# A change to a kernel

A Trainium2 kernel in raw Bass. Each change is traced through the code before it is run; then its result is given, and at the end why.

## The inputs

From the reference program:

~~~python
kernel_name = 'mk_adj_ffn_d1_adj_r2_d27da9'
~~~

The reference program's inputs, by name, type and shape:

~~~text
x: float32 [64, 128, 256]
adj: int32 [128, 128]
L0_gnn_W: float32 [256, 128]
L0_gnn_a: float32 [2, 128, 1]
L0_ffn_gate_w: float32 [16, 256]
L0_ffn_expert_bias: float32 [16]
L0_ffn_shared_gate_up: float32 [512, 256]
L0_ffn_shared_down: float32 [256, 256]
L0_ffn_expert_gate_up: float32 [16, 512, 256]
L0_ffn_expert_down: float32 [16, 256, 256]
~~~

## The kernel

This version passes the check below. Parts that the changes do not touch are left out, as marked.

~~~python
from contextlib import ExitStack
import concourse.bass as bass
from concourse import mybir
ALU = mybir.AluOpType
ACT = mybir.ActivationFunctionType
AX_X = mybir.AxisListType.X
F32 = mybir.dt.float32
F32R = mybir.dt.float32r
BF16 = mybir.dt.bfloat16
I32 = mybir.dt.int32
U32 = mybir.dt.uint32
P = 128
TILES = 64
TOKENS = TILES * P
D = 256
KD = D // P
O = 128
FF = 256
KF = FF // P
E = 16
TOP = 3
EPS = 1e-5
SLOPE = 0.2
NEG = -1e9
GS = 4
GROUPS = TILES // GS
REGION = TOKENS + P
TAG, GATE = D, D + E
ROW = D + 2 * E
LIST_ROWS = E * REGION + P
NO_ROW = 4 * TOKENS * TOP
SLOTS = (TOKENS * TOP + E * (P - 1)) // P
SLOTS += -SLOTS % 4
WIDE = 2 * FF
WX = KD * WIDE + KF * D
RING = 4
C_ID, C_LOW = 0, P
C_IOTA = 2 * P
C_BASE = C_IOTA + E
C_TAG = C_BASE + E
# ... lines 41 to 48 stand in the diff
    c = np.zeros((P, C_ALL), np.float32)
    p = np.arange(P)
    c[:, C_ID:C_ID + P] = np.eye(P)
    c[:, C_LOW:C_LOW + P] = p[:, None] < p[None, :]
    c[:, C_IOTA:C_IOTA + E] = np.arange(E)
    c[:, C_BASE:C_BASE + E] = np.arange(E) * REGION
    c[:, C_TAG:C_TAG + GS] = TOP * (P * np.arange(GS)[None, :] + p[:, None]) - 1
# ... lines 56 to 61 stand in the diff
        def sb(name, shape, dt):
            return ctx.enter_context(nc.sbuf_tensor(name, shape, dt))
        def sem(name):
            return ctx.enter_context(nc.semaphore(name))
        def wait(eng, s, value):
            if not (isinstance(value, int) and value <= 0):
                eng.wait_ge(s, value)
        def wait_alone(eng, s, value):
            value = value if isinstance(value, int) else eng.to_reg(value)
            eng.wait_ge(s_const, 16 * CONSTS)
            eng.wait_ge(s, value)
        lists = nc.dram_tensor("lists", [LIST_ROWS, ROW], F32).ap()
        split_w = nc.dram_tensor("split_w", [E, P, 2, WX], F32).ap()
        routed = nc.dram_tensor("routed", [TOKENS * TOP, D], F32).ap()
        routed_t = routed.rearrange("(t p k) d -> t p (k d)", p=P, k=TOP)
        X1 = sb("X1", [P, TILES, D], F32)
        ln2 = sb("ln2", [P, TILES, 2], F32)
        cs = sb("cs", [P, C_ALL], F32)
# ... lines 80 to 86 stand in the diff
        ats = sb("ats", [P, 2], F32)
        gws = sb("gws", [P, KD, E], F32)
        bias_s = sb("bias_s", [P, E], F32)
        adj_i = sb("adj_i", [P, P], I32)
# ... lines 91 to 93 left out
        wst = sb("wst", [P, WX], F32)
# ... lines 95 to 99 left out
        mv2 = sb("mv2", [P, GS, 2], F32)
        nw2 = sb("nw2", [P, 5, GS], F32)
# ... lines 102 to 104 left out
        att = sb("att", [P, GS, P], F32)
# ... lines 106 to 110 left out
        x2 = [sb(f"x2_{i}", [P, GS, ROW], F32) for i in range(2)]
# ... lines 112 to 126 left out
        before = sb("before", [P, 2, E], BF16)
# ... lines 128 to 131 left out
        pos = [sb(f"pos_{i}", [P, GS * TOP], I32) for i in range(2)]
        cnt = sb("cnt", [P, E], F32)
        nti = sb("nti", [P, E], I32)
        ntf = sb("ntf", [P, E], F32)
        cum = sb("cum", [P, E], F32)
# ... lines 137 to 143 stand in the diff
        xTh = sb("xTh", [P, 2, KD, P], F32R)
        xTl = sb("xTl", [P, 2, KD, P], F32R)
        gate = sb("gate", [P, 2, FF], F32)
        hid = sb("hid", [P, 2, FF], F32)
        hTh = sb("hTh", [P, 2, KF, P], F32R)
        hTl = sb("hTl", [P, 2, KF, P], F32R)
        ysb = [sb(f"ysb_{i}", [P, D], F32) for i in range(4)]
        yr = ring[:, 0].rearrange("p h c -> p (h c)").bitcast(F32).rearrange("p (u c) -> p u c", u=4)
# ... lines 152 to 160 stand in the diff
        s_wa = sem("wa_product")
        s_prep = sem("vector_prepared")
        s_win = sem("weights_in")
        s_whi = sem("weights_high")
# ... lines 165 to 168 left out
        s_ex2 = sem("guess2_steps")
        s_xn1 = sem("xn1_ready")
        s_t1 = sem("xn1_transposed")
        s_xnT = sem("xnT_ready")
# ... lines 173 to 184 stand in the diff
        s_ez = sem("exp_logits")
        s_rt = sem("route_steps")
        s_rk = sem("ranks")
        s_pos = sem("position_steps")
        s_scat = [sem(f"scattered{i}") for i in range(2)]
        s_cnt = sem("counts")
        s_tb = sem("table_steps")
        s_rows = sem("table_rows")
        s_pad = [sem(f"padded{i}") for i in range(2)]
        s_xl = [sem(f"list_tile_loaded{i}") for i in range(4)]
        s_w = sem("expert_weights_loaded")
        s_xsh = sem("shared_tile_ready")
        s_tx = sem("tile_transposed")
        s_xh = sem("tile_high")
        s_xlo = sem("tile_low")
        s_gu = sem("gate_up")
        s_sg = sem("gate_ready")
        s_hid = sem("hidden_ready")
        s_th = sem("hidden_transposed")
        s_hh = sem("hidden_high")
        s_hl = sem("hidden_low")
        s_dn = sem("down")
        s_y = sem("result_ready")
        s_dest = sem("dest_ready")
        s_ys = [sem(f"result_scattered{i}") for i in range(4)]
        s_yl = [sem(f"routed_loaded{i}") for i in range(4)]
        s_acc = sem("routed_added")
        s_fin = sem("tile_finished")
        s_store = sem("stored")
# ... lines 214 to 225 stand in the diff
                return None
            return n + lag, (p + lag) % 2, r + (p + lag) // 2
        def stages(eng, *parts):
            def step(n, p, r):
                for lag, part in parts:
                    g = ahead(n, p, r, lag)
                    if g is not None:
                        part(*g)
# ... lines 234 to 242 stand in the diff
                body(j, j % 4, j // 4, j < SLOTS)
            with eng.Fori(SLOTS // 4 + 1, total // 4 - 1) as i:
                for u in range(4):
                    body(4 * i + u, u, i, False)
            for j in range(total - 4, total + 1):
                body(j, j % 4, j // 4, False)
        def kind(j, in_b, lag):
            if not isinstance(j, int):
                return "list" if in_b else "shared"
            return "list" if 0 <= j + lag < SLOTS else "shared" if SLOTS <= j + lag < SLOTS + TILES else None
        block = ctx.enter_context(nc.Block())
        @block.sync
        def _(sp):
            for dst, src in ((cs[:], consts), (wts[:], wt), (ats[:], at), (gws[:], gate_wt), (bias_s[:], bias),
                             (adj_i[:], adj), (wext[:, :, 0:O], w)):
                sp.dma_start(dst, src).then_inc(s_const, 16)
            def load_x(c, p, r):
                wait(sp, s_x[p], 16 * r)
                sp.dma_start(X1[:, bass.ds(4 * c, 4), :], xg[bass.ds(c, 1)].squeeze(0)).then_inc(s_x[p], 16)
            def load_weights(m):
                wait(sp, s_wlo, m)
                sp.dma_start(wst[:], weights[bass.ds(m, 1)].squeeze(0)).then_inc(s_win, 16)
            def store_weights(e, p, r):
                sp.wait_ge(s_whi, e + 2)
                sp.wait_ge(s_wlo, e + 2)
                sp.dma_start(split_w[bass.ds(e, 1)].squeeze(0), ring[:, p].bitcast(F32)).then_inc(s_wout[p], 16)
# ... lines 269 to 278 left out
            sp.wait_ge(s_rows, 1)
            pad = cs[:, C_PAD:C_PAD + ROW]
            sp.dma_start(lists[E * REGION:E * REGION + P, :], pad).then_inc(s_pad[0], 16)
            for e in range(0, E, 2):
                c = sp.value_load(counts_i[0:1, e:e + 1], min_val=0, max_val=TOKENS)
                sp.dma_start(lists[bass.ds(c + e * REGION, P), :], pad).then_inc(s_pad[0], 16)
            sp.wait_ge(s_wout[0], 16 * (E // 2))
            sp.wait_ge(s_wout[1], 16 * (E // 2))
            for e in range(RING - 1):
                wait(sp, s_w, 16 * e)
                sp.dma_start(ring[:, e].bitcast(F32), split_w[e]).then_inc(s_w, 16)
            sp.wait_ge(s_scat[0], 16 * GROUP_SCATTERS * (GROUPS // 2))
            sp.wait_ge(s_scat[1], 16 * GROUP_SCATTERS * (GROUPS // 2))
# ... lines 292 to 298 stand in the diff
                with sp.If(first == 1):
                    e = sp.value_load(table[0:1, 0, bass.ds(j, 1)], min_val=0, max_val=E - RING)
                    sp.wait_ge(s_dn, j)
                    sp.wait_ge(s_w, 16 * (e + RING - 1))
                    sp.dma_start(ring[:, bass.ds((e + RING - 1) % RING, 1)].squeeze(1).bitcast(F32),
                                 split_w[bass.ds(e + RING - 1, 1)].squeeze(0)).then_inc(s_w, 16)
                with sp.Else():
                    pass
            for j in range(3):
# ... lines 308 to 322 stand in the diff
                            sp.wait_ge(s_ys[i], 16 * (SLOTS // 4))
                    wait(sp, s_fin, 2 * (j - SLOTS - 3) - 1)
                    sp.dma_start(yr[:, u], routed_t[bass.ds(j - SLOTS, 1)].squeeze(0)).then_inc(s_yl[u], 16)
                if kind(j, in_b, -4) == "shared":
                    sp.wait_ge(s_fin, 2 * (j - SLOTS - 3))
                    sp.dma_start(out[bass.ds(j - SLOTS - 4, 1)].squeeze(0),
                                 X1[:, bass.ds(j - SLOTS - 4, 1)].squeeze(1)).then_inc(s_store, 16)
            each_tile(sp, step_b)
            for t in range(TILES - 3, TILES):
                sp.wait_ge(s_fin, 2 * t + 2)
                sp.dma_start(out[t], X1[:, t]).then_inc(s_store, 16)
            sp.wait_ge(s_store, 16 * TILES)
        @block.gpsimd
        def _(pool):
            def scatter(a, p, r):
                wait_alone(pool, s_pos, POS_STEPS * a + POS_STEPS)
                for j in range(GS):
                    for k in range(TOP):
                        i = TOP * j + k
                        nc.gpsimd.indirect_dma_start(
                            out=lists, out_offset=bass.IndirectOffsetOnAxis(ap=pos[p][:, i:i + 1], axis=0),
                            in_=x2[p][:, j, :], in_offset=None).then_inc(s_scat[p], 16)
            stages(pool, (0, scatter))
            def take_dest(j, u, r):
                wait_alone(pool, s_xl[u], 16 * r + 16)
                wait(pool, s_ys[u], 16 * r)
                e = pool.value_load(table[0:1, 0, bass.ds(j, 1)], min_val=0, max_val=E - 1)
                nc.gpsimd.tensor_copy(dest[u][:], xs[u][:, bass.ds(e + TAG, 1)])
                nc.gpsimd.tensor_copy(gate_j[u][:], xs[u][:, bass.ds(e + GATE, 1)]).then_inc(s_dest, 1)
            def scatter_y(j, u):
                wait_alone(pool, s_y, j + 1)
                pool.wait_ge(s_dest, j + 1)
# ... lines 355 to 358 left out
            def add_routed(t, u, r0):
                pool.wait_ge(s_yl[u], 16 * r0 + 16)
                for k in range(1, TOP):
                    if k > 1:
                        pool.wait_ge(s_acc, (TOP - 1) * t + k - 1)
                    nc.gpsimd.tensor_tensor(yr[:, u, 0:D], yr[:, u, 0:D], yr[:, u, k * D:(k + 1) * D],
                                            ALU.add).then_inc(s_acc, 1)
            pool.wait_ge(s_rows, 1)
# ... lines 367 to 377 left out
        def _(act):
            nc.scalar.preload_act_table_set("natural_log_exp_and_others")
            act.wait_ge(s_const, 16 * CONSTS)
            def split_high(m, p, r):
                act.wait_ge(s_win, 16 * m + 16)
                if isinstance(m, int) and m == 0:
                    nc.scalar.activation(shared[:, 0], wst[:], ACT.Copy).then_inc(s_whi, 1)
                    return
                wait(act, s_wout[p], 16 * r)
                nc.scalar.activation(ring[:, p, 0], wst[:], ACT.Copy).then_inc(s_whi, 1)
            def guess(steps, ln_steps, count, nw, g):
# ... lines 389 to 391 left out
                nc.scalar.activation(nw[:, 2], nw[:, 1], ACT.Exp, scale=-0.5).then_inc(steps, 1)
            def guess1(g, p, r):
                guess(s_ex1, s_ln1, LN1_STEPS * g + 3, nw1, g)
            def guess2(b, p, r):
                guess(s_ex2, s_x1, X1_STEPS * b + 5, nw2, b)
            def exp_logits(a, p, r):
# ... lines 398 to 403 stand in the diff
                for j in range(GS):
                    last = nc.scalar.activation(prob[:, j], att[:, j], ACT.Exp, bias=nmax[:, j:j + 1],
                                                accum_out=psums[:, j:j + 1])
                last.then_inc(s_exp, 1)
            def norm1(c, p, r):
                act.wait_ge(s_ln1, LN1_STEPS * c + LN1_STEPS)
                wait(act, s_t1, c - 1)
                for j in range(GS):
                    last = nc.scalar.activation(xn1[:, p, j], X1[:, bass.ds(4 * c + j, 1)].squeeze(1), ACT.Identity,
                                                bias=ln1[:, p, j, 1:2], scale=ln1[:, p, j, 0:1])
                last.then_inc(s_xn1, 1)
            def copy_probT(b, p, r):
                act.wait_ge(s_tp, b + 1)
                wait(act, s_out, b)
                nc.scalar.activation(probT[:].rearrange("p j e -> p (j e)"), p_pt[:], ACT.Copy).then_inc(s_pT, 1)
            def copy_xnT(c, p, r):
                act.wait_ge(s_t1, c + 1)
                wait(act, s_h, c)
                nc.scalar.activation(xnT[:, 0], p_t[0][:], ACT.Copy)
                nc.scalar.activation(xnT[:, 1], p_t[1][:], ACT.Copy).then_inc(s_xnT, 1)
            def copy_h(c, p, r):
                act.wait_ge(s_h, c + 1)
                wait(act, s_out, c - 1)
                wait(act, s_x1, X1_STEPS * (c - 2) + 2)
                for i in range(2):
# ... lines 429 to 434 stand in the diff
                nc.scalar.activation(x2T[:, 0], p_t[0][:], ACT.Copy)
                nc.scalar.activation(x2T[:, 1], p_t[1][:], ACT.Copy).then_inc(s_x2T, 1)
# ... lines 437 to 461 stand in the diff
                wait(act, s_ys[u], 16 * r)
                act.wait_ge(s_dest, j + 1)
                nc.scalar.activation(ysb[u][:], p_y[u % 2][:, 0:D], ACT.Copy, scale=gate_j[u][:, 0:1]).then_inc(s_y, 1)
            def norm_shared(j, u):
                t = j - SLOTS
                wait(act, s_tx, j - 3)
                if isinstance(j, int) and j < SLOTS + 4:
                    act.wait_ge(s_dest, j - 3)
                nc.scalar.activation(xs[u][:, 0:D], X1[:, bass.ds(t, 1)].squeeze(1), ACT.Identity,
                                     bias=ln2[:, bass.ds(t, 1), 1], scale=ln2[:, bass.ds(t, 1), 0]).then_inc(s_xsh, 1)
            tile_high(0, 0)
            tile_high(1, 1)
            def step_b(j, u, r, in_b):
# ... lines 475 to 486 left out
        def _(dve):
            dve.wait_ge(s_const, 16 * CONSTS)
            nc.vector.tensor_copy(low_ones[:, 0:P], cs[:, C_LOW:C_LOW + P])
            nc.vector.memset(low_ones[:, P:2 * P], 1.0)
            nc.vector.memset(before[:, 0], 0.0)
            nc.vector.tensor_copy(tagbase[:], cs[:, C_TAG:C_TAG + GS])
            nc.vector.tensor_scalar(mask[:], adj_i[:], -1.0, 1.0, ALU.mult, ALU.add).then_inc(s_prep, 1)
            dve.wait_ge(s_prep, 1)
            nc.vector.tensor_scalar(mask[:], mask[:], NEG, None, ALU.mult).then_inc(s_prep, 1)
            dve.wait_ge(s_wa, 1)
            nc.vector.tensor_copy(wext[:, :, O:O + 2],
                                  p_h[0][:, 0:2 * KD].rearrange("p (k c) -> p k c", k=KD)).then_inc(s_prep, 1)
            def split_low(m, p):
                dve.wait_ge(s_whi, m + 1)
                first = isinstance(m, int) and m == 0
# ... lines 502 to 518 stand in the diff
                at0 = LN1_STEPS * c
                for j in range(GS):
                    last = nc.vector.bn_stats(st[:, j], X1[:, bass.ds(4 * c + j, 1)].squeeze(1))
                last.then_inc(s_ln1, 1)
                wait_alone(dve, s_ln1, at0 + 1)
# ... lines 524 to 526 left out
                dve.wait_ge(s_ln1, at0 + 2)
                nc.vector.tensor_scalar(nw1[:, 0], mv[:, :, 1], EPS, None, ALU.add).then_inc(s_ln1, 1)
            def newton(steps, at0, nw, mean, scale, shift):
                nc.vector.scalar_tensor_tensor(nw[:, 3], nw[:, 0], -0.5, nw[:, 2], ALU.mult, ALU.mult).then_inc(steps, 1)
                dve.wait_ge(steps, at0 + 1)
                nc.vector.tensor_tensor(nw[:, 4], nw[:, 3], nw[:, 2], ALU.mult).then_inc(steps, 1)
                dve.wait_ge(steps, at0 + 2)
                nc.vector.scalar_tensor_tensor(scale, nw[:, 4], 1.5, nw[:, 2], ALU.add, ALU.mult).then_inc(steps, 1)
                dve.wait_ge(steps, at0 + 3)
                nc.vector.scalar_tensor_tensor(shift, mean, -1.0, scale, ALU.mult, ALU.mult).then_inc(steps, 1)
            def newton1(c, p, r):
                dve.wait_ge(s_ex1, 2 * c + 2)
                wait(dve, s_xn1, c - 1)
                newton(s_ln1, LN1_STEPS * c + 3, nw1, mv[:, :, 0], ln1[:, p, :, 0], ln1[:, p, :, 1])
            def add_graph(b, p, r):
                dve.wait_ge(s_out, b + 1)
                at0 = X1_STEPS * b
                nc.vector.reciprocal(rsum[:], psums[:]).then_inc(s_x1, 1)
                dve.wait_ge(s_x1, at0 + 1)
                for j in range(GS):
                    xt = X1[:, bass.ds(4 * b + j, 1), 0:O].squeeze(1)
                    nc.vector.scalar_tensor_tensor(xt, p_o[:, j * O:(j + 1) * O], rsum[:, j:j + 1], xt,
                                                   ALU.mult, ALU.add)
                xh = X1[:, bass.ds(4 * b, GS), O:D]
                nc.vector.tensor_tensor(xh, xh, hsb[:, p, :, 0:O], ALU.add).then_inc(s_x1, 1)
                wait_alone(dve, s_x1, at0 + 2)
                for j in range(GS):
                    last = nc.vector.bn_stats(st2[:, j], X1[:, bass.ds(4 * b + j, 1)].squeeze(1))
                last.then_inc(s_x1, 1)
                wait_alone(dve, s_x1, at0 + 3)
                for j in range(GS):
                    last = nc.vector.bn_aggr(mv2[:, j], st2[:, j])
# ... lines 559 to 576 stand in the diff
                nc.vector.tensor_scalar(aff1[:], ez[:], 1.0, None, ALU.add).then_inc(s_rt, 1)
                dve.wait_ge(s_rt, at0 + 1)
                nc.vector.reciprocal(aff[:], aff1[:]).then_inc(s_rt, 1)
                dve.wait_ge(s_rt, at0 + 2)
                nc.vector.tensor_tensor(score[:], aff[:], bias_s[:].unsqueeze(1).to_broadcast([P, GS, E]),
                                        ALU.add).then_inc(s_rt, 1)
                wait_alone(dve, s_rt, at0 + 3)
# ... lines 584 to 586 left out
                wait_alone(dve, s_rt, at0 + 4)
# ... lines 588 to 590 left out
                dve.wait_ge(s_rt, at0 + 5)
                nc.vector.tensor_copy(topf[:], topi[:, :, 0:TOP]).then_inc(s_rt, 1)
                dve.wait_ge(s_rt, at0 + 6)
# ... lines 594 to 598 left out
                dve.wait_ge(s_rt, at0 + 7)
                with nc.allow_low_precision("zeros and ones"):
                    nc.vector.tensor_reduce(taken[:], onehot[:].rearrange("p j k e -> p j e k"), AX_X,
                                            ALU.add).then_inc(s_rt, 1)
                dve.wait_ge(s_rt, at0 + 8)
                nc.vector.tensor_tensor(sel[:], taken[:], aff[:], ALU.mult)
                nc.vector.scalar_tensor_tensor(tag1[:], onehot[:, :, 2], 2.0, taken[:], ALU.mult,
                                               ALU.add).then_inc(s_rt, 1)
                dve.wait_ge(s_rt, at0 + 9)
                nc.vector.tensor_tensor(tag2[:], tag1[:], onehot[:, :, 1], ALU.add)
                nc.vector.tensor_reduce(den[:, 0], sel[:], AX_X, ALU.add).then_inc(s_rt, 1)
                dve.wait_ge(s_rt, at0 + 10)
                nc.vector.tensor_tensor(x2[p][:, :, TAG:GATE], tag2[:],
                                        tagbase[:].unsqueeze(2).to_broadcast([P, GS, E]), ALU.add)
                nc.vector.tensor_scalar(den[:, 1], den[:, 0], 1e-9, None, ALU.add).then_inc(s_rt, 1)
                dve.wait_ge(s_rt, at0 + 11)
# ... lines 615 to 617 left out
                dve.wait_ge(s_rt, at0 + 12)
                with nc.allow_low_precision("whole numbers up to 64"):
                    nc.vector.tensor_tensor(before[:, 1 - p], before[:, p], newly[:], ALU.add)
                nc.vector.tensor_tensor(x2[p][:, :, GATE:ROW], aff[:], den[:, 2].unsqueeze(2).to_broadcast([P, GS, E]),
                                        ALU.mult).then_inc(s_rt, 1)
            def positions(a, p, r):
                at0 = POS_STEPS * a
                dve.wait_ge(s_rk, a + 1)
                nc.vector.tensor_tensor(rankb[:], p_rk.rearrange("p (j e) -> p j e", j=GS),
                                        cs[:, C_BASE:C_BASE + E].unsqueeze(1).to_broadcast([P, GS, E]),
                                        ALU.add).then_inc(s_pos, 1)
                dve.wait_ge(s_pos, at0 + 1)
                for j in range(GS):
                    last = nc.vector.tensor_tensor(selpos[:, j], onehot[:, j],
                                                   rankb[:, j].unsqueeze(1).to_broadcast([P, TOP, E]), ALU.mult)
                last.then_inc(s_pos, 1)
                dve.wait_ge(s_pos, at0 + 2)
                nc.vector.tensor_reduce(posf[:], selpos[:], AX_X, ALU.add).then_inc(s_pos, 1)
                dve.wait_ge(s_pos, at0 + 3)
                nc.vector.tensor_copy(pos[p][:], posf[:].rearrange("p j k -> p (j k)")).then_inc(s_pos, 1)
# ... lines 638 to 645 stand in the diff
            nc.vector.tensor_scalar(ntf[:], cnt[:], 1.0 / P, (P - 1) / 2 / P, ALU.mult, ALU.add).then_inc(s_tb, 1)
            nc.vector.tensor_copy(counts_i[:], cnt[0:1, :])
            dve.wait_ge(s_tb, 2)
# ... lines 649 to 652 left out
            nc.vector.tensor_tensor_scan(cum[:], cs[:, C_ONE:C_ONE + E], ntf[:], 0.0, ALU.mult, ALU.add)\
                .then_inc(s_tb, 1)
            dve.wait_ge(s_tb, 5)
            jt = cs[:, C_TILE:C_TILE + 2]
# ... lines 657 to 666 stand in the diff
            nc.vector.tensor_tensor(ej[:, 3], jt, ej[:, 1], ALU.is_equal)
            nc.vector.tensor_scalar(ej[:, 4], ej[:, 0], float(REGION), None, ALU.mult)
            nc.vector.tensor_scalar(ej[:, 6], ej[:, 0], float(E - RING), None, ALU.is_le)
            nc.vector.tensor_scalar(tv[:, 0], ej[:, 0], float(E - 1), None, ALU.min).then_inc(s_tb, 1)
            dve.wait_ge(s_tb, 9)
            nc.vector.scalar_tensor_tensor(ej[:, 5], ej[:, 2], float(P), ej[:, 4], ALU.mult, ALU.add)
            nc.vector.tensor_tensor(tv[:, 2], ej[:, 3], ej[:, 6], ALU.mult).then_inc(s_tb, 1)
            dve.wait_ge(s_tb, 10)
# ... lines 675 to 681 stand in the diff
                                        xTh[:, u % 2].rearrange("p k t -> p (k t)").bitcast(F32),
                                        ALU.subtract).then_inc(s_xlo, 1)
            def hidden_low(j, u):
                dve.wait_ge(s_hh, j + 1)
                nc.vector.tensor_tensor(hTl[:, u % 2].rearrange("p k t -> p (k t)"), p_hT[u % 2][:, 0:FF],
                                        hTh[:, u % 2].rearrange("p k t -> p (k t)").bitcast(F32),
# ... lines 688 to 694 stand in the diff
                t = j - SLOTS
                xt = X1[:, bass.ds(t, 1)].squeeze(1)
                dve.wait_ge(s_acc, (TOP - 1) * (t + 1))
                dve.wait_ge(s_xsh, t + 1)
                nc.vector.tensor_tensor(xt, yr[:, u, 0:D], xt, ALU.add).then_inc(s_fin, 1)
                dve.wait_ge(s_fin, 2 * t + 1)
                dve.wait_ge(s_dn, j + 1)
                nc.vector.tensor_tensor(xt, p_y[u % 2][:, 0:D], xt, ALU.add).then_inc(s_fin, 1)
            tile_low(0, 0)
            tile_low(1, 1)
            def step_b(j, u, r, in_b):
                if kind(j, in_b, -1):
# ... lines 707 to 709 left out
                if kind(j, in_b, 2):
                    tile_low(j + 2, (u + 2) % 4)
                if kind(j, in_b, -1) == "shared":
# ... lines 713 to 715 left out
        def _(pe):
            pe.wait_ge(s_const, 16 * CONSTS)
            for k in range(KD):
                last = nc.tensor.matmul(p_h[0][:, 2 * k:2 * k + 2], wts[:, k * P:(k + 1) * P], ats[:],
                                        start=True, stop=True)
            last.then_inc(s_wa, 1)
# ... lines 722 to 728 stand in the diff
                    last = nc.tensor.matmul(dst, ident, hsb[:, p, j, O:O + 1].to_broadcast([P, P]),
                                            start=False, stop=True)
# ... lines 731 to 743 stand in the diff
                        last = nc.tensor.transpose(p_t[k][:, j * P:(j + 1) * P], xn1[:, p, j, k * P:(k + 1) * P], ident)
                last.then_inc(s_t1, 1)
            def attend(b, p, r):
                pe.wait_ge(s_pT, b + 1)
                wait(pe, s_x1, X1_STEPS * (b - 1) + 2)
                for j in range(GS):
                    last = nc.tensor.matmul(p_o[:, j * O:(j + 1) * O], probT[:, j], hsb[:, p, j, 0:O],
                                            start=True, stop=True)
                last.then_inc(s_out, 1)
            def ranks(a, p, r):
                pe.wait_ge(s_rt, ROUTE_STEPS * a + 8)
                nc.tensor.matmul(p_rk, lower, taken[:].rearrange("p j e -> p (j e)"), start=True, stop=False)
                for j in range(GS - 1):
                    n = GS - 1 - j
                    nc.tensor.matmul(p_rk[:, (j + 1) * E:].rearrange("p (j e) -> p j e", j=n), ones,
                                     taken[:, j:j + 1].to_broadcast([P, n, E]), start=False, stop=False)
                nc.tensor.matmul(p_rk.rearrange("p (j e) -> p j e", j=GS), ones,
                                 before[:, p:p + 1].to_broadcast([P, GS, E]), start=False, stop=True).then_inc(s_rk, 1)
            def project(c, p, r):
                pe.wait_ge(s_xnT, c + 1)
                wait(pe, s_hsb, c)
                for j in range(GS):
                    for k in range(KD):
                        last = nc.tensor.matmul(p_h[j // 2][:, (j % 2) * (O + 2):(j % 2 + 1) * (O + 2)],
                                                xnT[:, k, j * P:(j + 1) * P], wext[:, k],
# ... lines 769 to 776 stand in the diff
                last.then_inc(s_t2, 1)
            def logits(b, p, r):
                pe.wait_ge(s_x2T, b + 1)
                wait(pe, s_ez, b)
                for j in range(GS):
                    for k in range(KD):
# ... lines 783 to 798 stand in the diff
                if what == "list":
# ... lines 800 to 853 stand in the diff
    import numpy as np
    import concourse.bacc as bacc
    from concourse.bass_utils import run_bass_kernel_spmd
# ... lines 857 to 859 left out
    gate_up = np.concatenate([np.asarray(L0_ffn_shared_gate_up)[None], np.asarray(L0_ffn_expert_gate_up)])
    down = np.concatenate([np.asarray(L0_ffn_shared_down)[None], np.asarray(L0_ffn_expert_down)])
    weights = np.concatenate([chunks(gate_up.transpose(0, 2, 1)), chunks(down.transpose(0, 2, 1))], axis=2)
    w = np.asarray(L0_gnn_W)
    arrays = {
        "x": np.asarray(x),
        "adj": np.asarray(adj),
# ... lines 867 to 881 left out
~~~

## The check

Each version is built for the chip and then run in the instruction-level simulator with its race detector on. The run must end, and the outputs must be finite and agree with the reference within bounds. A version can fail by a data race, a semaphore race, a deadlock, NaN or inf, wrong values, a read of memory that it has not written, or a refusal by the build. The simulator fills memory that was never written with NaN and refuses most reads of bytes that still belong to an earlier tile.

## Change 1, to the kernel above

~~~diff
--- before.py
+++ after.py
@@ -41,8 +41,9 @@
 C_TILE = C_TAG + GS
 C_PAD = C_TILE + 2
 C_ONE = C_PAD + ROW
-C_ALL = C_ONE + E
-LN1_STEPS, ATT_STEPS, X1_STEPS, ROUTE_STEPS, POS_STEPS = 7, 4, 10, 13, 4
+C_MOVE = C_ONE + E
+C_ALL = C_MOVE + E
+LN1_STEPS, ATT_STEPS, X1_STEPS, ROUTE_STEPS, POS_STEPS = 7, 3, 9, 13, 4
 GROUP_SCATTERS = GS * TOP
 def constants():
     import numpy as np
@@ -56,6 +57,8 @@
     c[:, C_TILE:C_TILE + 2] = P * np.arange(2)[None, :] + p[:, None]
     c[:, C_PAD + TAG:C_PAD + GATE] = NO_ROW
     c[:, C_ONE:C_ONE + E] = 1.0
+    place = 2 * WX * (np.arange(E + 1) % RING)
+    c[:, C_MOVE:C_MOVE + E] = place[1:] - place[:-1]
     return c
 def build(nc, x, adj, w, wt, at, gate_wt, bias, weights, consts, out):
     with ExitStack() as ctx:
@@ -80,7 +83,7 @@
         ident = cs[:, C_ID:C_ID + P]
         ring = sb("ring", [P, RING, 2, WX], F32R)
         shared = sb("shared", [P, 2, WX], F32R)
-        table = sb("table", [1, 3, 2 * P], I32)
+        table = sb("table", [1, 4, 2 * P], I32)
         counts_i = sb("counts_i", [1, E], I32)
         wext = sb("wext", [P, KD, O + 2], F32)
         wts = sb("wts", [P, D], F32)
@@ -137,7 +140,8 @@
         ended = sb("ended", [P, 2, E], F32)
         tmp2 = sb("tmp2", [P, 2, E], F32)
         ej = sb("ej", [P, 8, 2], F32)
-        tv = sb("tv", [P, 3, 2], F32)
+        tv = sb("tv", [P, 4, 2], F32)
+        tmp3 = sb("tmp3", [P, 2, E], F32)
         xs = [sb(f"xs_{i}", [P, ROW], F32) for i in range(4)]
         gate_j = [sb(f"gate_j_{i}", [P, 1], F32) for i in range(4)]
         dest = [sb(f"dest_{i}", [P, 1], I32) for i in range(4)]
@@ -152,9 +156,9 @@
         bank = [ctx.enter_context(nc.psum_tensor(f"bank{i}", [P, 512], F32)) for i in range(8)]
         p_t = bank[0:2]
         p_h = bank[2:4]
-        p_n, p_pt, p_o = bank[4], bank[5], bank[6]
+        p_n, p_pt, p_o = bank[4], bank[4], bank[6]
         p_lg = bank[7][:, 0:GS * E]
-        p_rk = bank[7][:, 256:256 + GS * E]
+        p_rk = bank[5][:, 0:GS * E]
         p_xT, p_gu, p_hT, p_y = bank[0:2], bank[2:4], bank[4:6], bank[6:8]
         s_const = sem("const_loaded")
         s_x = [sem(f"x_loaded{i}") for i in range(2)]
@@ -173,12 +177,14 @@
         s_h = sem("h_product")
         s_hsb = sem("h_ready")
         s_nb = sem("neighbour_rows")
+        s_slope = sem("scores_sloped")
         s_att = sem("attention_steps")
         s_exp = sem("prob_ready")
         s_tp = sem("prob_transposed")
         s_pT = sem("probT_ready")
         s_out = sem("attended")
         s_x1 = sem("x1_steps")
+        s_x2 = sem("x2_ready")
         s_t2 = sem("x2_transposed")
         s_x2T = sem("x2T_ready")
         s_lg = sem("logits")
@@ -214,12 +220,12 @@
         CONSTS = 7
         xg = x.rearrange("(g j) p d -> g p j d", j=GS)
         def each_group(eng, body):
-            for n in range(-3, 3):
+            for n in range(-4, 2):
                 body(n, n % 2, n // 2)
             with eng.Fori(1, (GROUPS - 4) // 2) as i:
+                body(2 * i, 0, i)
                 body(2 * i + 1, 1, i)
-                body(2 * i + 2, 0, i + 1)
-            for n in range(GROUPS - 3, GROUPS):
+            for n in range(GROUPS - 4, GROUPS):
                 body(n, n % 2, n // 2)
         def ahead(n, p, r, lag):
             if isinstance(n, int) and not 0 <= n + lag < GROUPS:
@@ -234,9 +240,9 @@
             each_group(eng, step)
         def each_tile(eng, body):
             total = SLOTS + TILES
-            for j in range(0, 4):
+            for j in range(0, 8):
                 body(j, j % 4, j // 4, True)
-            with eng.Fori(1, SLOTS // 4 - 1) as i:
+            with eng.Fori(2, SLOTS // 4 - 1) as i:
                 for u in range(4):
                     body(4 * i + u, u, i, True)
             for j in range(SLOTS - 4, SLOTS + 4):
@@ -292,7 +298,11 @@
             sp.wait_ge(s_pad[0], 16 * (E // 2 + 1))
             sp.wait_ge(s_pad[1], 16 * (E // 2))
             def load_tile(j, u):
+                e = sp.value_load(table[0:1, 0, bass.ds(j, 1)], min_val=0, max_val=E - 1)
                 row = sp.value_load(table[0:1, 1, bass.ds(j, 1)], min_val=0, max_val=E * REGION)
+                wait(sp, s_tx, j - 3)
+                wait(sp, s_dest, j - 3)
+                sp.wait_ge(s_w, 16 * (e + 1))
                 sp.dma_start(xs[u][:], lists[bass.ds(row, P), :]).then_inc(s_xl[u], 16)
             def next_expert(j):
                 first = sp.value_load(table[0:1, 2, bass.ds(j, 1)], min_val=0, max_val=1)
@@ -308,15 +318,13 @@
                 load_tile(j, j)
             def step_b(j, u, r, in_b):
                 ahead = 3
-                if kind(j, in_b, ahead) == "list":
-                    wait(sp, s_tx, j)
-                    wait(sp, s_dest, j)
-                    load_tile(j + ahead, (u + ahead) % 4)
                 if isinstance(j, int) and j == 0:
                     sp.wait_ge(s_w, 16 * (RING - 1))
                     sp.dma_start(ring[:, RING - 1].bitcast(F32), split_w[RING - 1]).then_inc(s_w, 16)
                 elif kind(j, in_b, 0) == "list":
                     next_expert(j)
+                if kind(j, in_b, ahead) == "list":
+                    load_tile(j + ahead, (u + ahead) % 4)
                 if kind(j, in_b, 0) == "shared":
                     if isinstance(j, int) and j == SLOTS:
                         for i in range(4):
@@ -398,6 +406,9 @@
                 act.wait_ge(s_lg, a + 1)
                 wait(act, s_rt, ROUTE_STEPS * (a - 1) + 1)
                 nc.scalar.activation(ez[:].rearrange("p j e -> p (j e)"), p_lg, ACT.Exp, scale=-1.0).then_inc(s_ez, 1)
+            def slope(b, p, r):
+                act.wait_ge(s_nb, b + 1)
+                nc.scalar.activation(att[:].rearrange("p j n -> p (j n)"), p_n[:], ACT.Copy, scale=SLOPE).then_inc(s_slope, 1)
             def exp_scores(b, p, r):
                 act.wait_ge(s_att, ATT_STEPS * b + ATT_STEPS)
                 wait(act, s_tp, b)
@@ -429,6 +440,14 @@
                     last = nc.scalar.activation(hsb[:, p, 2 * i:2 * i + 2],
                                                 p_h[i][:, 0:2 * (O + 2)].rearrange("p (j n) -> p j n", j=2), ACT.Copy)
                 last.then_inc(s_hsb, 1)
+            def norm2(b, p, r):
+                act.wait_ge(s_x1, X1_STEPS * b + X1_STEPS)
+                wait(act, s_scat[p], 16 * GROUP_SCATTERS * r)
+                for j in range(GS):
+                    t = 4 * b + j
+                    last = nc.scalar.activation(x2[p][:, j, 0:D], X1[:, bass.ds(t, 1)].squeeze(1), ACT.Identity,
+                                                bias=ln2[:, bass.ds(t, 1), 1], scale=ln2[:, bass.ds(t, 1), 0])
+                last.then_inc(s_x2, 1)
             def copy_x2T(b, p, r):
                 act.wait_ge(s_t2, b + 1)
                 wait(act, s_lg, b)
@@ -437,25 +456,22 @@
             def split_next(n, p, r):
                 split_high(n + 1, p, r)
             split_high(0, 0, 0)
-            stages(act, (0, copy_x2T), (2, norm1), (0, exp_logits), (1, exp_scores), (2, copy_xnT), (3, guess1),
-                   (1, copy_probT), (2, copy_h), (0, split_next), (1, guess2))
+            stages(act, (2, slope), (3, norm1), (1, guess2), (3, copy_xnT), (2, exp_scores), (3, copy_h), (2, copy_probT),
+                   (1, norm2), (1, copy_x2T), (4, guess1), (0, split_next), (1, exp_logits))
             act.wait_ge(s_rows, 1)
             for e in range(1, E, 2):
                 c = act.value_load(counts_i[0:1, e:e + 1], min_val=0, max_val=TOKENS)
                 act.dma_start(lists[bass.ds(c + e * REGION, P), :], cs[:, C_PAD:C_PAD + ROW]).then_inc(s_pad[1], 16)
             def tile_high(j, u):
                 act.wait_ge(s_tx, j + 1)
-                wait(act, s_gu, j - 1)
                 nc.scalar.activation(xTh[:, u % 2].rearrange("p k t -> p (k t)"), p_xT[u % 2][:, 0:D],
                                      ACT.Copy).then_inc(s_xh, 1)
             def hidden_high(j, u):
                 act.wait_ge(s_th, j + 1)
-                wait(act, s_dn, j - 1)
                 nc.scalar.activation(hTh[:, u % 2].rearrange("p k t -> p (k t)"), p_hT[u % 2][:, 0:FF],
                                      ACT.Copy).then_inc(s_hh, 1)
             def silu(j, u):
                 act.wait_ge(s_gu, j + 1)
-                wait(act, s_hid, j - 1)
                 nc.scalar.activation(gate[:, u % 2], p_gu[u % 2][:, 0:FF], ACT.Silu).then_inc(s_sg, 1)
             def result(j, u, r):
                 act.wait_ge(s_dn, j + 1)
@@ -502,17 +518,14 @@
                 dst = shared if first else ring[:, p]
                 nc.vector.tensor_tensor(dst[:, 1], wst[:], dst[:, 0].bitcast(F32), ALU.subtract).then_inc(s_wlo, 1)
             def attention(b, p, r):
-                dve.wait_ge(s_nb, b + 1)
-                wait(dve, s_exp, b)
+                dve.wait_ge(s_slope, b + 1)
                 at0 = ATT_STEPS * b
                 pn = p_n[:].rearrange("p (j n) -> p j n", j=GS)
-                nc.vector.tensor_scalar(att[:], pn, SLOPE, None, ALU.mult).then_inc(s_att, 1)
+                nc.vector.tensor_tensor(att[:], att[:], pn, ALU.max).then_inc(s_att, 1)
                 dve.wait_ge(s_att, at0 + 1)
-                nc.vector.tensor_tensor(att[:], att[:], pn, ALU.max).then_inc(s_att, 1)
-                dve.wait_ge(s_att, at0 + 2)
                 nc.vector.tensor_tensor(att[:], att[:], mask[:].unsqueeze(1).to_broadcast([P, GS, P]),
                                         ALU.add).then_inc(s_att, 1)
-                dve.wait_ge(s_att, at0 + 3)
+                dve.wait_ge(s_att, at0 + 2)
                 nc.vector.tensor_reduce(nmax[:], att[:], AX_X, ALU.max, negate=True).then_inc(s_att, 1)
             def stats1(c, p, r):
                 wait_alone(dve, s_x[p], 16 * r + 16)
@@ -559,18 +572,10 @@
                 last.then_inc(s_x1, 1)
                 dve.wait_ge(s_x1, at0 + 4)
                 nc.vector.tensor_scalar(nw2[:, 0], mv2[:, :, 1], EPS, None, ALU.add).then_inc(s_x1, 1)
-            def norm2(b, p, r):
+            def newton2(b, p, r):
                 dve.wait_ge(s_ex2, 2 * b + 2)
-                at0 = X1_STEPS * b + 5
-                newton(s_x1, at0, nw2, mv2[:, :, 0], ln2[:, bass.ds(4 * b, GS), 0], ln2[:, bass.ds(4 * b, GS), 1])
-                dve.wait_ge(s_x1, at0 + 4)
-                wait(dve, s_scat[p], 16 * GROUP_SCATTERS * r)
-                for j in range(GS):
-                    t = 4 * b + j
-                    last = nc.vector.tensor_scalar(x2[p][:, j, 0:D], X1[:, bass.ds(t, 1)].squeeze(1),
-                                                   ln2[:, bass.ds(t, 1), 0], ln2[:, bass.ds(t, 1), 1],
-                                                   ALU.mult, ALU.add)
-                last.then_inc(s_x1, 1)
+                newton(s_x1, X1_STEPS * b + 5, nw2, mv2[:, :, 0], ln2[:, bass.ds(4 * b, GS), 0],
+                       ln2[:, bass.ds(4 * b, GS), 1])
             def route(a, p, r):
                 at0 = ROUTE_STEPS * a
                 dve.wait_ge(s_ez, a + 1)
@@ -638,8 +643,8 @@
             def split_next(n, p, r):
                 split_low(n + 1, p)
             split_low(0, 0)
-            stages(dve, (1, attention), (3, stats1), (0, route), (3, newton1), (1, add_graph), (0, positions),
-                   (0, split_next), (1, norm2))
+            stages(dve, (1, add_graph), (2, attention), (0, route), (1, newton2), (4, stats1),
+                   (0, positions), (0, split_next), (4, newton1))
             dve.wait_ge(s_cnt, 1)
             nc.vector.tensor_copy(cnt[:], bank[7][:, 0:E]).then_inc(s_tb, 1)
             dve.wait_ge(s_tb, 1)
@@ -657,10 +662,13 @@
             nc.vector.tensor_tensor(ended[:], cum[:].unsqueeze(1).to_broadcast([P, 2, E]),
                                     jt.unsqueeze(2).to_broadcast([P, 2, E]), ALU.is_le).then_inc(s_tb, 1)
             dve.wait_ge(s_tb, 6)
+            nc.vector.tensor_tensor(tmp3[:], ended[:], cs[:, C_MOVE:C_MOVE + E].unsqueeze(1).to_broadcast([P, 2, E]),
+                                    ALU.mult)
             nc.vector.tensor_reduce(ej[:, 0], ended[:], AX_X, ALU.add)
             nc.vector.tensor_tensor(tmp2[:], ended[:], ntf[:].unsqueeze(1).to_broadcast([P, 2, E]),
                                     ALU.mult).then_inc(s_tb, 1)
             dve.wait_ge(s_tb, 7)
+            nc.vector.tensor_reduce(tv[:, 3], tmp3[:], AX_X, ALU.add)
             nc.vector.tensor_reduce(ej[:, 1], tmp2[:], AX_X, ALU.add).then_inc(s_tb, 1)
             dve.wait_ge(s_tb, 8)
             nc.vector.tensor_tensor(ej[:, 2], jt, ej[:, 1], ALU.subtract)
@@ -675,7 +683,7 @@
             nc.vector.tensor_scalar(tv[:, 1], ej[:, 5], float(E * REGION), None, ALU.min).then_inc(s_tb, 1)
             dve.wait_ge(s_tb, 12)
             nc.vector.tensor_copy(table[:, 0:2].rearrange("p v j -> p (v j)"), bank[6][0:1, :])
-            nc.vector.tensor_copy(table[:, 2], bank[5][0:1, 0:2 * P]).then_inc(s_rows, 1)
+            nc.vector.tensor_copy(table[:, 2:4].rearrange("p v j -> p (v j)"), bank[5][0:1, :]).then_inc(s_rows, 1)
             def tile_low(j, u):
                 dve.wait_ge(s_xh, j + 1)
                 nc.vector.tensor_tensor(xTl[:, u % 2].rearrange("p k t -> p (k t)"), p_xT[u % 2][:, 0:D],
@@ -688,7 +696,6 @@
                                         ALU.subtract).then_inc(s_hl, 1)
             def multiply(j, u):
                 dve.wait_ge(s_sg, j + 1)
-                wait(dve, s_th, j - 1)
                 nc.vector.tensor_tensor(hid[:, u % 2], p_gu[u % 2][:, FF:WIDE], gate[:, u % 2],
                                         ALU.mult).then_inc(s_hid, 1)
             def finish(j, u):
@@ -722,7 +729,7 @@
             pe.wait_ge(s_prep, 3)
             def score_sums(b, p, r):
                 pe.wait_ge(s_hsb, b + 1)
-                wait(pe, s_att, ATT_STEPS * (b - 1) + 2)
+                wait(pe, s_pT, b)
                 for j in range(GS):
                     dst = p_n[:, j * P:(j + 1) * P]
                     nc.tensor.matmul(dst, hsb[:, p, j, O + 1:O + 2].to_broadcast([P, P]), ident, start=True, stop=False)
@@ -731,13 +738,12 @@
                 last.then_inc(s_nb, 1)
             def transpose_prob(b, p, r):
                 pe.wait_ge(s_exp, b + 1)
-                wait(pe, s_pT, b)
                 for j in range(GS):
                     last = nc.tensor.transpose(p_pt[:, j * P:(j + 1) * P], prob[:, j], ident)
                 last.then_inc(s_tp, 1)
             def transpose_xn1(c, p, r):
                 pe.wait_ge(s_xn1, c + 1)
-                wait(pe, s_x2T, c - 1)
+                wait(pe, s_x2T, c - 2)
                 wait(pe, s_xnT, c)
                 for k in range(KD):
                     for j in range(GS):
@@ -769,8 +775,7 @@
                                                 start=(k == 0), stop=(k == KD - 1))
                 last.then_inc(s_h, 1)
             def transpose_x2(b, p, r):
-                pe.wait_ge(s_x1, X1_STEPS * b + X1_STEPS)
-                pe.wait_ge(s_xnT, b + 2) if not isinstance(b, int) or b < GROUPS - 1 else None
+                pe.wait_ge(s_x2, b + 1)
                 for k in range(KD):
                     for j in range(GS):
                         last = nc.tensor.transpose(p_t[k][:, j * P:(j + 1) * P], x2[p][:, j, k * P:(k + 1) * P], ident)
@@ -783,16 +788,17 @@
                         last = nc.tensor.matmul(p_lg[:, j * E:(j + 1) * E], x2T[:, k, j * P:(j + 1) * P], gws[:, k],
                                                 start=(k == 0), stop=(k == KD - 1))
                 last.then_inc(s_lg, 1)
-            stages(pe, (1, score_sums), (0, transpose_x2), (0, logits), (2, transpose_xn1), (1, transpose_prob),
-                   (2, project), (1, attend), (0, ranks))
+            stages(pe, (2, score_sums), (3, transpose_xn1), (3, project), (2, transpose_prob),
+                   (0, ranks), (2, attend), (1, transpose_x2), (1, logits))
             pe.wait_ge(s_rt, ROUTE_STEPS * GROUPS)
             pe.wait_ge(s_pos, POS_STEPS * GROUPS)
             nc.tensor.matmul(bank[7][:, 0:E], ones, before[:, GROUPS % 2], start=True, stop=True).then_inc(s_cnt, 1)
             pe.wait_ge(s_tb, 11)
-            for v in range(3):
+            for v in range(4):
                 for h in range(2):
-                    dst = bank[6][0:1, v * 2 * P + h * P:v * 2 * P + h * P + P] if v < 2 else bank[5][0:1, h * P:h * P + P]
-                    last = nc.tensor.matmul(dst, tv[:, v, h:h + 1], ident, start=True, stop=True)
+                    at0 = (v % 2) * 2 * P + h * P
+                    last = nc.tensor.matmul(bank[6 - v // 2][0:1, at0:at0 + P], tv[:, v, h:h + 1], ident,
+                                            start=True, stop=True)
             last.then_inc(s_tb, 1)
             pe.wait_ge(s_rows, 1)
             def transpose_tile(j, u, r, what):
@@ -800,54 +806,57 @@
                     pe.wait_ge(s_xl[u], 16 * r + 16)
                 else:
                     pe.wait_ge(s_xsh, j - SLOTS + 1)
-                wait(pe, s_xlo, j - 1)
                 for k in range(KD):
                     last = nc.tensor.transpose(p_xT[u % 2][:, k * P:(k + 1) * P], xs[u][:, k * P:(k + 1) * P], ident)
                 last.then_inc(s_tx, 1)
-            def expert(j, what):
+            ring_w = ring[:].rearrange("p r h c -> p (r h c)")
+            places = [pe.alloc_register(f"place{i}") for i in range(4)]
+            def load_place(j, u):
+                pe.reg_load(places[u], table[0:1, 3, bass.ds(j, 1)])
+            def product(dst, xh, xl, u, what, at0, width, first, last_one):
                 if what == "shared":
-                    return shared[:, 0], shared[:, 1]
-                e = pe.value_load(table[0:1, 0, bass.ds(j, 1)], min_val=0, max_val=E - 1)
-                pe.wait_ge(s_w, 16 * (e + 1))
-                slot = bass.ds(e % RING, 1)
-                return ring[:, slot, 0].squeeze(1), ring[:, slot, 1].squeeze(1)
-            def products(dst, xh, xl, wh, wl, width, at0, n):
-                for k in range(n):
-                    cols = slice(at0 + k * width, at0 + (k + 1) * width)
-                    nc.tensor.matmul(dst, xh[:, k], wh[:, cols], start=(k == 0), stop=False)
-                    nc.tensor.matmul(dst, xh[:, k], wl[:, cols], start=False, stop=False)
-                    last = nc.tensor.matmul(dst, xl[:, k], wh[:, cols], start=False, stop=(k == n - 1))
-                return last
-            def gate_up(j, u, what):
-                wh, wl = expert(j, what)
-                pe.wait_ge(s_xlo, j + 1)
-                wait(pe, s_hid, j - 1)
-                products(p_gu[u % 2][:, 0:WIDE], xTh[:, u % 2], xTl[:, u % 2], wh, wl, WIDE, 0, KD).then_inc(s_gu, 1)
+                    wh, wl = (shared[:, h, at0:at0 + width] for h in range(2))
+                else:
+                    place = pe.snap(places[u], min_val=0, max_val=(RING - 1) * 2 * WX)
+                    wh, wl = (ring_w[:, bass.ds(place + (h * WX + at0), width)] for h in range(2))
+                nc.tensor.matmul(dst, xh, wh, start=first, stop=False)
+                nc.tensor.matmul(dst, xl, wh, start=False, stop=False)
+                return nc.tensor.matmul(dst, xh, wl, start=False, stop=last_one)
+            def gate_up(j, u, what, k):
+                if k == 0:
+                    pe.wait_ge(s_xlo, j + 1)
+                last = product(p_gu[u % 2][:, 0:WIDE], xTh[:, u % 2, k], xTl[:, u % 2, k], u, what, k * WIDE, WIDE,
+                               k == 0, k == KD - 1)
+                if k == KD - 1:
+                    last.then_inc(s_gu, 1)
             def transpose_hidden(j, u):
                 pe.wait_ge(s_hid, j + 1)
-                wait(pe, s_hl, j - 1)
                 for k in range(KF):
                     last = nc.tensor.transpose(p_hT[u % 2][:, k * P:(k + 1) * P], hid[:, u % 2, k * P:(k + 1) * P], ident)
                 last.then_inc(s_th, 1)
-            def down(j, u, what, before_that):
-                wh, wl = expert(j, what)
+            def down(j, u, what):
                 pe.wait_ge(s_hl, j + 1)
-                if before_that == "list":
-                    wait(pe, s_y, j - 1)
-                elif before_that == "shared":
-                    wait(pe, s_fin, 2 * (j - 1 - SLOTS))
-                products(p_y[u % 2][:, 0:D], hTh[:, u % 2], hTl[:, u % 2], wh, wl, D, KD * WIDE, KF).then_inc(s_dn, 1)
+                for k in range(KF):
+                    last = product(p_y[u % 2][:, 0:D], hTh[:, u % 2, k], hTl[:, u % 2, k], u, what,
+                                   KD * WIDE + k * D, D, k == 0, k == KF - 1)
+                last.then_inc(s_dn, 1)
+            load_place(0, 0)
             transpose_tile(0, 0, 0, "list")
             transpose_tile(1, 1, 0, "list")
             def step_b(j, u, r, in_b):
+                what = kind(j, in_b, 0)
+                if what:
+                    gate_up(j, u, what, 0)
                 if kind(j, in_b, -1):
                     transpose_hidden(j - 1, (u - 1) % 4)
-                if kind(j, in_b, 0):
-                    gate_up(j, u, kind(j, in_b, 0))
+                if what:
+                    gate_up(j, u, what, 1)
                 if kind(j, in_b, 2):
                     transpose_tile(j + 2, (u + 2) % 4, r + (u + 2) // 4, kind(j, in_b, 2))
+                if kind(j, in_b, 1) == "list":
+                    load_place(j + 1, (u + 1) % 4)
                 if kind(j, in_b, -1):
-                    down(j - 1, (u - 1) % 4, kind(j, in_b, -1), kind(j, in_b, -3))
+                    down(j - 1, (u - 1) % 4, kind(j, in_b, -1))
             each_tile(pe, step_b)
 def kernel(x, adj, L0_gnn_W, L0_gnn_a, L0_ffn_gate_w, L0_ffn_expert_bias, L0_ffn_shared_gate_up,
            L0_ffn_shared_down, L0_ffn_expert_gate_up, L0_ffn_expert_down):
~~~

### Trace

**Step 1, the hunks in order.**
- Constants: `C_MOVE` (E columns), `C_ALL` +16, `ATT_STEPS` 3, `X1_STEPS` 9; `place` differences.
- `table` becomes [1,4,256], `tv` [P,4,2], and `tmp3` is new.
- PSUM: `p_pt` moves to bank 4 (shared with `p_n`), `p_rk` to bank 5.
- Semaphores `s_slope` and `s_x2` are new.
- `each_group` starts at -4; `each_tile` has a static head of 8.
- sync: `load_tile` gains waits on `s_tx`, `s_dest`, `s_w`; `next_expert` goes before it.
- ACT: `slope` and `norm2` are new, with a new stage order; waits leave `tile_high`, `hidden_high`, `silu`.
- DVE: `attention` is shorter, `newton2` replaces `norm2`, stage order changes, a place row is computed, and `multiply` loses a wait.
- PE: waits change in `score_sums`, `transpose_prob`, `transpose_xn1`, `transpose_x2`; four table rows; registers `places`; `gate_up` is split by k; waits leave `transpose_tile`, `transpose_hidden`, `gate_up`, `down`.

**Step 2, loop ranges.** GROUPS is 16. The head covers n=-4..1. `Fori(1, 6)` gives i=1..5, n=2..11 with p=0,1 and r=i. The tail is 12..15. Lag 4 reaches 15 at n=11. SLOTS = 26608//128 = 207, rounded to 208. Tiles run 0..7, then i=2..50 (8..203), then 204..211. Every number occurs once.

**Step 3, step counts.** `attention` increments three times, waiting at +1 and +2. `add_graph` increments five times and `newton` four, giving 9, so `newton2` starting at 9b+5 matches. `copy_h` still waits 9(c-2)+2, the residual step.

**Step 4, bank 4 with two users.** Can `score_sums(b)` overwrite live data? It waits `s_pT` >= b. `copy_probT(b-1)` follows `s_tp`, `s_exp`, all `s_att` steps and `s_slope` of b-1, so both score readers and the transposed-probability reader are finished. `transpose_prob(b)` waits `s_exp` b+1, which follows the max that reads `p_n`. Its dropped `s_pT` wait survives in `score_sums(b)`, earlier on PE.

**Step 5, att, nmax, psums.** `slope(b)` overwrites `att` after `s_nb` b+1, which carries `s_exp` of b-1, so the removed `wait(dve, s_exp, b)` is covered, for `nmax` too. `psums` is rewritten by `exp_scores(b)` after `s_att` of b. On DVE `add_graph(b-1)` precedes `attention(b)` in iteration b-2 and waits for its reciprocal.

**Step 6, banks 0 and 1.** `transpose_xn1(n+3)` follows `transpose_x2(n)`; the wait `s_x2T` >= c-2 = n+1 means exactly that `copy_x2T(n)` ended. `transpose_x2(n+1)` follows `copy_xnT(n+3)`, and `project` on PE has already waited `s_xnT` n+4. At n=13 no `project` runs; `transpose_x2(14)` needs `copy_x2T(13)`, for which `logits(13)` waited `s_x2T` 14.

**Step 7, bank 5 and x2.** `ranks(a)` waits 13a+8. DVE reaches that only after `positions(a-1)` waited for its own read of `p_rk`. `norm2` waits `s_x1` 9b+9 before reading `ln2`, and `s_scat[p]` before writing. `route` now relies on `s_ez`, `s_lg`, `s_t2`, `s_x2` to inherit the scatter wait; the chain is complete, and reaches `scatter` through `s_pos`.

**Step 8, a cycle in iteration n?** PE starts `score_sums(n+2)` from older `copy_h` and `copy_probT`. ACT then runs slope, norm1 (newton1 of the previous iteration) and guess2 (fed by DVE's first stage). `copy_xnT(n+3)` lets `project` go; `attention(n+2)` lets `exp_scores` go. `route(n)` needs the previous `exp_logits`, then feeds `ranks(n)`. `newton2`, `norm2`, `transpose_x2`, `copy_x2T`, `guess1`, `split_high`, `split_low`, `newton1` follow in sequence. No cycle appears. The sync lines that issue the x loads for `stats1` at lag 4 are left out, so whether x(n+4) is issued before sync blocks on weights cannot be checked.

**Step 9, the place row.** The sum over ended experts telescopes to 3072·(e mod 4), at most 9216. Highest use: 9216+1536+1280+256 = 12288, the flat ring's exact width. With all 16 ended the place is slot 0 rather than 3. Those are padding tiles beyond every list; slot 0 holds expert 12, written and never replaced by another expert, and `NO_ROW` tags identify them. `tmp3` is written before the seventh `s_tb` increment and reduced after waiting 7. Rows 2 and 3 fill 512 columns of bank 5, copied before `s_rows`.

**Step 10, registers.** `load_place(j+1)` writes register (u+1)%4 while `down(j-1)` uses (u-1)%4: distinct. `load_place(0, 0)` covers the first tile. The Trainium skill does not say how `reg_load` behaves; the code loads after `s_rows` and snaps at each use.

**Step 11, weights without a PE wait.** sync waits `s_w` 16(e+1) before issuing the tile load, and PE waits `s_xl`. Can sync block itself? At step j `next_expert(j)` runs first; tile j+3 needs at most expert e(j)+3 when each expert has a tile. `s_dn` >= j needs PE step j, whose tile j+2 was issued at sync step j-1. Slot (e+3)%4 is refilled only after down(j-1).

**Step 12, removed tile waits.** `transpose_tile(j)` follows `gate_up(j-2)`, which waited `s_xlo` j-1. `tile_high(j)` waits `s_tx` j+1, after that product's reads: the Trainium skill's TensorE page says MATMULs complete in program order. `gate_up(j)` follows `transpose_hidden(j-2)`, which waited `s_hid` j-1; this serves `silu` and `multiply` too. `transpose_hidden(j)` follows `down(j-2)`, which waited `s_hl` j-1, and `hidden_high(j)` inherits it.

**Step 13, banks 6 and 7.** `down(j)` lost its wait for the reader of tile j-2. It has `s_hl` j+1, produced on DVE after `s_hh` from ACT. `finish(j-2)` stands in DVE step j-1, before `hidden_low(j)` in step j+1. For list tiles it depends on `result(j-2)` preceding `hidden_high(j)` on ACT; that step body is left out, though any lag of one or two steps orders it on a strict FIFO.

**Step 14, split accumulation.** k=0 opens bank 2+u%2, `transpose_hidden` uses bank 4 or 5, and k=1 continues with start=False. The Trainium skill's PSUM page confines the clear to the written bank, so the partial sum survives.

**Step 15, forecast.** No printed line leads to a fault. The riskiest new access is `down(j)` into `p_y`, closed by `pe.wait_ge(s_hl, j + 1)` with engine order behind it. The unseen sync lines leave some deadlock risk. A pass is expected.

Verdict before the run: it passes the check (chance of passing: 77 in 100).

### Result

The version passed the check.

## Why change 1 passed

A near version failed with a data race:

~~~text
PsumBankConflict: PSUM bank conflict (core 0): PE WRITE(bank7) and the earlier DVE READ(bank7) both use PSUM bank 7, partitions 0-31, and nothing orders them: the earlier instruction is DVE instruction #145 and engine PE is only synchronized with DVE instructions through #135.
Prior Instruction I-4084 : DVE TensorTensor wait:S[ranks]>=1 out=[dt.float32@rankb_set:[[64, 128], [1, 64]]] in=[dt.float32@bank7_set+256:[[512, 128], [1, 64]], dt.float32@cs_set+272:[[614, 128], [0, 4], [1, 16]]] op=AluOpType.add  update:S[position_steps]++1
[cut]
~~~

From that version to this one:

~~~diff
--- before.py
+++ after.py
@@ -157,7 +157,7 @@
         p_t = bank[0:2]
         p_h = bank[2:4]
-        p_n, p_pt, p_o = bank[4], bank[5], bank[6]
+        p_n, p_pt, p_o = bank[4], bank[4], bank[6]
         p_lg = bank[7][:, 0:GS * E]
-        p_rk = bank[7][:, 256:256 + GS * E]
+        p_rk = bank[5][:, 0:GS * E]
         p_xT, p_gu, p_hT, p_y = bank[0:2], bank[2:4], bank[4:6], bank[6:8]
         s_const = sem("const_loaded")
@@ -300,6 +300,8 @@
             def load_tile(j, u):
                 e = sp.value_load(table[0:1, 0, bass.ds(j, 1)], min_val=0, max_val=E - 1)
+                row = sp.value_load(table[0:1, 1, bass.ds(j, 1)], min_val=0, max_val=E * REGION)
+                wait(sp, s_tx, j - 3)
+                wait(sp, s_dest, j - 3)
                 sp.wait_ge(s_w, 16 * (e + 1))
-                row = sp.value_load(table[0:1, 1, bass.ds(j, 1)], min_val=0, max_val=E * REGION)
                 sp.dma_start(xs[u][:], lists[bass.ds(row, P), :]).then_inc(s_xl[u], 16)
             def next_expert(j):
@@ -323,6 +325,4 @@
                     next_expert(j)
                 if kind(j, in_b, ahead) == "list":
-                    wait(sp, s_tx, j)
-                    wait(sp, s_dest, j)
                     load_tile(j + ahead, (u + ahead) % 4)
                 if kind(j, in_b, 0) == "shared":
@@ -730,5 +730,5 @@
             def score_sums(b, p, r):
                 pe.wait_ge(s_hsb, b + 1)
-                wait(pe, s_att, ATT_STEPS * (b - 1) + 1)
+                wait(pe, s_pT, b)
                 for j in range(GS):
                     dst = p_n[:, j * P:(j + 1) * P]
@@ -739,5 +739,4 @@
             def transpose_prob(b, p, r):
                 pe.wait_ge(s_exp, b + 1)
-                wait(pe, s_pT, b)
                 for j in range(GS):
                     last = nc.tensor.transpose(p_pt[:, j * P:(j + 1) * P], prob[:, j], ident)
~~~

The place most likely to break was the rank bank. In PE iteration n, `logits(n+1)` comes after `ranks(n)`. DVE reads those ranks in `positions(n)`, which now comes after `newton2(n+1)`. The chain into `logits(n+1)` (`s_x2T`, `s_t2`, `s_x2`, `s_x1`) therefore reaches only DVE work before that read.

The near version kept `p_rk = bank[7][:, 256:256 + GS * E]` beside `p_lg`. Its message names the DVE read waiting `S[ranks]>=1` at `bank7_set+256`, #145, with PE synchronized only through #135. That read is `rankb` in `positions(0)`. The PE write is not named; `logits(1)` is likely. Disjoint columns do not help, because the Trainium skill's PSUM page forbids two engines on one bank and quadrant.

Now `p_rk = bank[5][:, 0:GS * E]` has one writer in the loop, `ranks`. `ranks(a)` waits `ROUTE_STEPS * a + 8`, which DVE reaches only after `positions(a-1)`. The kernel before the change had `norm2` at lag 1 after `positions`, so `s_x1` covered the read.

The move sends `p_pt` to bank 4. There `wait(pe, s_pT, b)` in `score_sums` holds back the next scores until `copy_probT(b-1)` is done, and `s_exp` orders `transpose_prob` after the score readers.

On a chip. No chip run of this version is shown, and a pass in the simulator leaves that open.

The trace in hindsight. The forecast was right. Steps 4 and 7 decided it: they close the two users of bank 4 and the new rank bank. The trace did not say why the ranks had to leave bank 7, nor trace `logits(n+1)` against `positions(n)`. It also left the remaining bank 7 pair, `logits` and `exp_logits`, unexamined; `wait(pe, s_ez, b)` orders it. Steps 8 and 13 leaned on left-out sync lines and step bodies, and step 11 assumed that each expert has a tile. The pass settles steps 8 and 13 for the simulator. For step 11 it settles only the checked inputs; an expert without tiles is not shown.

To carry over. When pipeline stages are reordered, list for each PSUM bank every writer and reader, disjoint columns included. Check that the next writer's wait chain reaches past the last reader's place in its engine's new order.
